# A change to a kernel

A Trainium2 kernel in raw Bass. Each change is traced through the code before it is run; then its result is given, and at the end why.

## The inputs

From the reference program:

~~~python
kernel_name = 'mk_adj_resnorm_d1_adj_r2_b0c785'
_drawn_inputs = setup_inputs
def setup_inputs(seed: int=0):
    np.random.seed(seed)
    _w = jnp.asarray
    def _rec_inputs():
        import jax
        import jax.numpy as jnp
        _gk = jax.random.key(seed)
        x = -0.0005207 + 1.001 * jax.random.normal(jax.random.fold_in(_gk, 1), (4096, 128), jnp.float32)
        _a = jax.random.bernoulli(jax.random.fold_in(_gk, 2), 0.00390625, (4096, 4096))
        _a = jnp.logical_or(_a, jnp.swapaxes(_a, -1, -2))
        _a = jnp.logical_or(_a, jnp.eye(4096, dtype=bool))
        adj = _a.astype(jnp.int32)
        return (x, adj)
    x, adj = _rec_inputs()
    def _L0_gnn_setup():
        import jax, jax.numpy as jnp
        import numpy as np
        N = 4096
        IN_CH = 128
        HID = 128
        NEG_INF = -1000000000.0
        key = jax.random.key(seed)
        ks = jax.random.split(key, 7)
        inlayer = jax.random.normal(ks[0], (N, IN_CH), dtype=jnp.float32)
        adj_mat = jax.random.randint(ks[1], (N, N), 0, 2, dtype=jnp.int32)
        s0 = (6.0 / (IN_CH + HID)) ** 0.5
        s1 = (6.0 / (HID + 1)) ** 0.5
        W = jax.random.uniform(ks[2], (HID, IN_CH), jnp.float32, -s0, s0)
        w1 = jax.random.uniform(ks[3], (1, HID), jnp.float32, -s1, s1)
        b1 = jax.random.uniform(ks[4], (1,), jnp.float32, -s1, s1)
        w2 = jax.random.uniform(ks[5], (1, HID), jnp.float32, -s1, s1)
        b2 = jax.random.uniform(ks[6], (1,), jnp.float32, -s1, s1)
        return {'inlayer': inlayer, 'adj_mat': adj_mat, 'W': W, 'w1': w1, 'b1': b1, 'w2': w2, 'b2': b2}
    _L0_gnn_all = _L0_gnn_setup()
    _L0_gnn_in = {k: v for k, v in _L0_gnn_all.items() if k in ('W', 'w1', 'b1', 'w2', 'b2')}
    del _L0_gnn_all
    return {'x': x, 'adj': adj, 'L0_gnn_W': _L0_gnn_in['W'], 'L0_gnn_w1': _L0_gnn_in['w1'], 'L0_gnn_b1': _L0_gnn_in['b1'], 'L0_gnn_w2': _L0_gnn_in['w2'], 'L0_gnn_b2': _L0_gnn_in['b2']}
def setup_inputs(seed=0):
    import zlib
    import numpy as np
    out = dict(_drawn_inputs(seed))
    spreads = {}
    factors = {}
    for name, (base, spread) in spreads.items():
        noise = np.random.default_rng([zlib.crc32(name.encode()), seed]).standard_normal(out[name].shape)
        drawn = base * np.exp(spread * noise) if base else spread * noise
        out[name] = jnp.asarray(drawn.astype(out[name].dtype))
    for name, factor in factors.items():
        out[name] = (out[name] * factor).astype(out[name].dtype)
    return out
~~~

## The kernel

This version passes the check below. Parts that the changes do not touch are left out, as marked.

~~~python
from contextlib import ExitStack
import concourse.bass as bass
from concourse import mybir
ALU = mybir.AluOpType
ACT = mybir.ActivationFunctionType
F32 = mybir.dt.float32
F16 = mybir.dt.float16
BF16 = mybir.dt.bfloat16
FP8 = mybir.dt.float8e5
I32 = mybir.dt.int32
U32 = mybir.dt.uint32
I8 = mybir.dt.int8
AX_X = mybir.AxisListType.X
P = 128
SQ = 32
# ... lines 16 to 18 left out
SCALE = 64.0
LOW = 2048.0
# ... lines 21 to 23 left out
X_MAX = 510.0
X_MIN = 0.25
# ... lines 26 to 28 left out
def gat_kernel(nc, x, adj, W, w1, b1, w2, b2, out):
    N, D = x.shape
    NT = N // P
    QT = 4
    NQ = NT // QT
    A = P // SQ
    JA = N // A
    NK = JA // SQ
    KB = 4
    NB = NK // KB
    G = P // SQ
    DV = D + 1
    BCH = 4
    CN = NK // BCH
    NXB = NK // KB
    TB = G * JA
    adj_v = adj.rearrange("(t s g) (a c) -> t a s g c", s=SQ, g=G, a=A)
    x_cols = x.rearrange("(a b r k) d -> a r b (k d)", a=A, b=NB, r=SQ)
# ... lines 47 to 49 left out
    with ExitStack() as ctx:
        def sb(name, shape, dt):
            return ctx.enter_context(nc.sbuf_tensor(name, shape, dt))
        def sem(name):
            return ctx.enter_context(nc.semaphore(name))
        nat = sb("nat", [P, QT, TB], I32)
        mn = sb("mn", [P, 2, TB], I8)
        sgn = sb("sgn", [P, QT, TB], I8)
        msk = sb("msk", [P, QT, 2, TB], I8)
        bt = sb("bt", [P, 2, NK * 2 * DV], F16)
# ... lines 60 to 66 stand in the diff
        ybuf = post.rearrange("p s m c d -> p (s m c d)")[:, 0:NK * D].rearrange("p (h n d) -> p h n d", h=BCH, n=CN)
        mn_w = [mn[:, i].bitcast(U32) for i in range(2)]
        sgn_w = [sgn[:, i].bitcast(U32) for i in range(QT)]
        turned = [msk[:, i, 1].bitcast(U32) for i in range(QT)]
        plus_w = [msk[:, i, 0].bitcast(U32) for i in range(QT)]
        mask_f = [[msk[:, i, m].bitcast(FP8).rearrange("p (b i k) -> p b k i", b=NB, k=KB) for m in range(2)]
                  for i in range(QT)]
# ... lines 74 to 87 stand in the diff
        f1s = sb("f1s", [P, A, NK], F32)
        alike = sb("alike", [P, P], F32)
# ... lines 90 to 96 stand in the diff
        rng = sb("rng", [P, 4], F32)
        flag = sb("flag", [P, 1], I32)
        nF2 = sb("nF2", [P, 1], F32)
# ... lines 100 to 105 stand in the diff
        ac = sb("ac", [P, 2, NT], F32)
        xt8 = sb("xt8", [P, NB], F32)
        xt1 = sb("xt1", [P, 1], F32)
        xeps = sb("xeps", [P, DV], F32)
        ntot = sb("ntot", [P, QT, DV], F32)
        rec = sb("rec", [P, QT], F32)
        bns = sb("bns", [P, 2, QT, 6], F32)
        mv = sb("mv", [P, 2, QT, 2], F32)
# ... lines 114 to 118 left out
        rec_l, vpe_l, rstd_l, nmr_l = (own[:, i] for i in range(4))
        gnmax = sb("gnmax", [P, 1], F32)
        gden = sb("gden", [P, 1], F32)
        ps = ctx.enter_context(nc.psum_tensor("ps", [P, 8, 512], F32))
        STAT_BANK = (3, 7)
        FIRST = 2
        F2_PE = (0, 2)
        F2_AT = (FIRST * KB, NK - FIRST * KB)
# ... lines 127 to 133 stand in the diff
        ident_zero = sem("ident_zero")
        same_step = sem("same_step")
        consts_ready = sem("consts_ready")
        pick_ready = sem("pick_ready")
# ... lines 138 to 144 stand in the diff
        w12_ready = sem("w12_ready")
        x_turned = sem("x_turned")
        xT_ready = sem("xT_ready")
        f1_made = sem("f1_made")
        f1s_ready = sem("f1s_ready")
        alike_ready = sem("alike_ready")
# ... lines 151 to 157 stand in the diff
        diag_ready = sem("diag_ready")
        gst_made = sem("gst_made")
        gst_ready = sem("gst_ready")
        nF2_ready = sem("nF2_ready")
        rng_step = sem("rng_step")
        exp_ready = sem("exp_ready")
        cs_ready = [sem(f"cs_ready{m}") for m in range(2)]
        den_hi = [sem(f"den_hi{m}") for m in range(2)]
        den_ready = [sem(f"den_ready{m}") for m in range(2)]
# ... lines 167 to 171 left out
        hi_ready = [sem(f"hi_ready{m}") for m in range(2)]
# ... lines 173 to 217 left out
        def xl_chunk(h):
            return xl.rearrange("p (n d) -> p n d", n=NK)[:, h * CN:(h + 1) * CN, :]
# ... lines 220 to 227 left out
        def load_x(eng, a, h):
            bs = slice(h * NB // BCH, (h + 1) * NB // BCH)
            eng.dma_start(xl[a * SQ:(a + 1) * SQ, :].rearrange("r (b n) -> r b n", b=NB)[:, bs],
                          x_cols[a][:, bs]).then_inc(xl_in[h], 16)
# ... lines 232 to 234 left out
        def store_last(eng, c, w, g):
            eng.dma_start(out_g[NQ - 1, g][:, c:c + w],
                          post[g * SQ:(g + 1) * SQ, 1, 0, c:c + w, 0:D]).then_inc(last_stored, 16)
        @block.sync
        def _(sp):
            def load_near(t, c):
                for a in range(A // 2):
# ... lines 242 to 246 left out
            sp.dma_start(wsb[:, :], W).then_inc(w_in, 16)
            for h in range(BCH):
                for a in range(A // 2):
# ... lines 250 to 255 left out
            with sp.If(go):
# ... lines 257 to 268 left out
                for i, (c, w) in enumerate(((0, 2), (2, 1))):
# ... lines 270 to 278 left out
            with sp.Else():
                for c in range(QT):
                    sp.wait_ge(nat_in[c], 16 * A * (2 if c < AHEAD else 1))
# ... lines 282 to 290 left out
                                         ybt[g * SQ:(g + 1) * SQ, 1, 0, :]).then_inc(g_stored, 16)
                        sp.wait_ge(g_stored, 16 * G * (QT * q + c + 1))
                        apart(sp)
            sp.nop()
        @block.gpsimd
        def _(pool):
            pool.memset(ident[:, :], 0.0).then_inc(ident_zero, 1)
            pool.memset(ones[:, :], 1.0)
# ... lines 299 to 304 stand in the diff
            pool.wait_ge(same_step, 1)
            pool.affine_select(out=same[:, :], in_=same[:, :], compare_op=ALU.is_ge, fill=0.0, base=0,
                               pattern=[[-SQ, A], [0, SQ]], channel_multiplier=1).then_inc(same_step, 1)
# ... lines 308 to 313 stand in the diff
                pool.dma_start(xn[g * SQ:(g + 1) * SQ, :, :], x_g[g]).then_inc(xn_in, 16)
            pool.wait_ge(f1n_ready, G)
            pool.wait_ge(gst_ready, 2)
            pool.tensor_scalar(gsum[:, :], f1n[:, :], gst[:, 0:1], None, ALU.add).then_inc(row_step, 1)
            pool.tensor_scalar(ea[:, 1, :], f1n[:, :], NEG_SLOPE, None, ALU.mult).then_inc(row_step, 1)
            pool.wait_ge(row_step, 2)
            pool.tensor_scalar(mrow[:, :], gsum[:, :], 0.0, NEG_SLOPE, ALU.min, ALU.mult).then_inc(row_step, 1)
            pool.tensor_scalar(ea[:, 0, :], gsum[:, :], 0.0, None, ALU.max).then_inc(row_step, 1)
            pool.wait_ge(row_step, 4)
            pool.tensor_tensor(mrow[:, :], mrow[:, :], ea[:, 0, :], ALU.add).then_inc(row_step, 1)
            pool.wait_ge(row_step, 5)
            pool.tensor_tensor(ea[:, 0, :], gsum[:, :], mrow[:, :], ALU.subtract)
            pool.tensor_tensor(ea[:, 1, :], ea[:, 1, :], mrow[:, :], ALU.subtract).then_inc(ea_ready, 1)
            pool.tensor_tensor(rng[:, 0:1], gst[:, 0:1], gst[:, 1:2], ALU.add).then_inc(rng_step, 1)
            pool.tensor_scalar(rng[:, 1:2], gst[:, 0:1], gst[:, 1:2], None, ALU.max).then_inc(rng_step, 1)
# ... lines 329 to 336 stand in the diff
            pool.wait_ge(rng_step, 8)
            pool.tensor_tensor(rng[:, 0:1], rng[:, 0:1], rng[:, 1:2], ALU.mult).then_inc(rng_step, 1)
            pool.wait_ge(rng_step, 9)
            pool.tensor_scalar(flag[:, :], rng[:, 0:1], rng[:, 2:3], None, ALU.mult).then_inc(flag_ready, 1)
            go = fast(pool)
            with pool.If(go):
                def rows(q, s):
                    pool.wait_ge(mv_ready, q + 1)
                    apart(pool)
                    pool.tensor_scalar(nmr[:, s], mv[:, s, :, 0], -1.0, None, ALU.mult)
                    pool.tensor_scalar(vpe[:, :], mv[:, s, :, 1], EPS, None, ALU.add).then_inc(pool_step, 1)
# ... lines 348 to 350 left out
                    pool.tensor_tensor(nmr[:, s], nmr[:, s], rstd[:, s], ALU.mult).then_inc(rstd_ready, 1)
# ... lines 352 to 362 left out
                for i, (c, w) in enumerate(((0, 2), (2, 1), (3, 1))):
# ... lines 364 to 366 left out
                    if c < QT - 1:
                        pool.tensor_scalar(nmr_l[:, c:c + w], mv[:, 1, c:c + w, 0], -1.0, None,
                                           ALU.mult).then_inc(last_scale_step, 1)
                        pool.wait_ge(last_scale_step, 2 * i + 1)
                        pool.wait_ge(last_rstd_ready, i + 1)
                        pool.tensor_tensor(nmr_l[:, c:c + w], nmr_l[:, c:c + w], rstd_l[:, c:c + w],
                                           ALU.mult).then_inc(last_scale_step, 1)
            with pool.Else():
                with pool.Fori(0, NT) as t:
                    pool.wait_ge(mv_ready, t + 1)
                    apart(pool)
                    pool.tensor_scalar(vpe[:, 0:1], mv[:, 0, 0, 1:2], EPS, None, ALU.add).then_inc(pool_step, 1)
                    pool.wait_ge(pool_step, t + 1)
                    pool.tensor_tensor(rstd[:, 0, 0:1], vpe[:, 0:1], mhalf[:, 0:1], ALU.pow).then_inc(g_rstd, 1)
            pool.nop()
        @block.scalar
# ... lines 383 to 390 stand in the diff
                if h == 1:
                    act.wait_ge(consts_ready, 1)
                    act.activation(ac[:, 0, 0:1], ones[:, 0:1], ACT.Copy)
            def load_far(t, c):
                for a in range(A // 2, A):
                    load_part(act, t, c, a)
            def signs(t, c, between=None):
                for g in range(G):
                    ins = act.activation(sgn[:, c, g * JA:(g + 1) * JA], f2b[:, :], ACT.Sign,
                                         bias=nf1l[:, bass.ds(G * t + g, 1)], scale=-1.0)
                    if g == 1 and between:
                        between()
                ins.then_inc(sign_ready, 1)
            def xT_out(b):
# ... lines 405 to 416 stand in the diff
                act.activation(btv[m][:, :, D], src[:, :], ACT.Copy, scale=SCALE).then_inc(den_hi[m], 1)
            def scale_act(h):
                act.wait_ge(cs_ready[0], 1)
                act.wait_ge(table_ready[1], h + 1)
                for i in range(CN):
                    ins = act.activation(ybuf[:, h, i], xl_chunk(h)[:, i], ACT.Copy,
                                         scale=cs[:, 0, h * CN + i:h * CN + i + 1])
                ins.then_inc(y_act, 1)
            def rows_out():
                act.wait_ge(nf1_made, 2)
                for g in range(G):
                    rows = slice(g * SQ, (g + 1) * SQ)
                    act.activation(f1n[rows, :], ps[rows, 6, 128:256].rearrange("p (t g) -> p t g", g=G)[:, :, g],
                                   ACT.Copy, scale=-1.0).then_inc(f1n_ready, 1)
                act.activation(nf1l[:, FIRST * KB:], ps[:, 6, 128 + FIRST * KB:256], ACT.Copy).then_inc(nf1l_ready, 1)
                act.wait_ge(xsum_made, 1)
                act.activation(xeps[:, 0:D], ps[:, 0, 0:D], ACT.Copy, scale=LOW * TINY / N).then_inc(xeps_ready, 1)
            def split_x(m, h):
                if m == 0 and h < 2:
# ... lines 436 to 441 stand in the diff
                               scale=1.0 / LOW).then_inc(hi_ready[m], 1)
# ... lines 443 to 458 stand in the diff
            signs(0, 0, between=lambda: xT_out(5))
            load_far(3, 3)
            split_x(1, 0)
            xT_out(6)
            act.wait_ge(nF2_ready, 1)
            act.activation(be[:, :], f2l[:, :], ACT.Exp, bias=nF2[:, 0:1]).then_inc(exp_ready, 1)
            scales(0, be)
            split_x(1, 1)
# ... lines 467 to 475 stand in the diff
            act.wait_ge(cast_done, 2)
            load_far(QT + 1, 1)
            scale_act(1)
            split_x(0, 1)
            split_x(0, 2)
            split_x(0, 3)
            act.wait_ge(nf1l_ready, 2)
# ... lines 483 to 490 left out
            act.activation(ac[:, 0, :], ac[:, 0, :], ACT.Copy, scale=0.5).then_inc(rows_ready, 1)
            go = fast(act)
            with act.If(go):
# ... lines 494 to 499 left out
                def evacuate(q, s, c):
# ... lines 501 to 503 left out
                    for m in range(2):
                        ins = act.activation(post[:, s, m, c, :], ps[:, 2 * c + m, 0:2 * DV], ACT.Copy,
                                             scale=ac[:, m, bass.ds(QT * q + c, 1)])
                    ins.then_inc(sums_out, 1)
                def normalise(q, s):
                    act.wait_ge(rstd_ready, q + 1)
                    for c in range(QT):
                        ins = act.activation(ybt[:, s, c, :], ybt[:, s, c, :], ACT.Identity,
                                             bias=nmr[:, s, c:c + 1], scale=rstd[:, s, c:c + 1])
                    ins.then_inc(out_ready, 1)
# ... lines 514 to 537 left out
                def evacuate_minus(c):
                    t = NT - QT + c
                    act.wait_ge(minus_made, t - EARLY + 1)
                    act.activation(post[:, 1, 1, c, :], ps[:, 2 * c + 1, 0:2 * DV], ACT.Copy,
                                   scale=ac[:, 1, t:t + 1]).then_inc(sums_out, 1)
                def normalise_last(i, c, w):
                    act.wait_ge(last_scale_step, 2 * (i + 1))
                    for k in range(c, c + w):
                        rows = post[:, 1, 0, k, 0:D]
                        ins = act.activation(rows, rows, ACT.Identity, bias=nmr_l[:, k:k + 1],
                                             scale=rstd_l[:, k:k + 1])
                    ins.then_inc(last_ready, 1)
# ... lines 550 to 557 left out
                for g in range(G // 2, G):
                    store_last(act, QT - 1, 1, g)
            with act.Else():
                P_nat = sgn[:, :].rearrange("p t n -> p (t n)").bitcast(F32)
                with act.Fori(0, NT) as t:
                    act.wait_ge(g_max_ready, t + 1)
                    act.activation(P_nat, P_nat, ACT.Exp, bias=gnmax[:, 0:1],
                                   accum_out=gden[:, 0:1]).then_inc(g_exp_ready, 1)
# ... lines 566 to 582 stand in the diff
                              ).then_inc(f2b_ready, 1)
            def spread_f1(part, n0, n1, bank, at):
                w = n1 - n0
                dve.wait_ge(f1_made, part + 1)
                dve.scalar_tensor_tensor(out=f1s[:, :, n0:n1],
                                         in0=ps[:, bank, None, at:at + w].to_broadcast([P, A, w]),
                                         scalar=b12[:, 0:1],
                                         in1=same.rearrange("p (a s) -> p a s", a=A)[:, :, 0:1].to_broadcast([P, A, w]),
                                         op0=ALU.add, op1=ALU.mult).then_inc(f1s_ready, 1)
            def stat_max(j, c0, c1):
                w = c1 - c0
                dve.wait_ge(stat_turned, j + 1)
                dve.tensor_reduce(stmax[0:w, j:j + 1], ps[0:w, STAT_BANK[j], P:2 * P], AX_X,
                                  ALU.max).then_inc(stmax_ready, 1)
                dve.wait_ge(stmax_ready, j + 1)
                dve.tensor_scalar(stdiag[0:w, c0:c1], ident[0:w, 0:w], stmax[0:w, j:j + 1], None,
                                  ALU.mult).then_inc(diag_ready, 1)
            def stat_out(j, c0, c1):
                dve.wait_ge(gst_made, j + 1)
                dve.tensor_copy(gst[:, c0:c1], ps[:, STAT_BANK[j], 64 + c0:64 + c1]).then_inc(gst_ready, 1)
                dve.wait_ge(gst_ready, j + 1)
            def scale_x(m, h):
                part = slice(h * CN, (h + 1) * CN)
                dve.tensor_tensor(ybuf[:, h], xl_chunk(h), cs[:, m, part, None].to_broadcast([P, CN, D]),
                                  ALU.mult).then_inc(y_ready[m], 1)
            def low_x(m, h):
                part = slice(h * CN, (h + 1) * CN)
# ... lines 610 to 619 stand in the diff
            def combine(t, c):
                dve.wait_ge(cast_done, t + 1)
                dve.wait_ge(sign_ready, t + 1)
                dve.scalar_tensor_tensor(out=mn_w[c % 2], in0=sgn_w[c], scalar=MINUS, in1=mn_w[c % 2],
                                         op0=ALU.bitwise_xor, op1=ALU.bitwise_and).then_inc(comb_done, 1)
            def turn(t, c):
                dve.wait_ge(comb_done, t + 1)
                if not (isinstance(t, int) and t < QT):
# ... lines 628 to 632 left out
                dve.tensor_scalar(plus_w[c], turned[c], PLUS, 1, ALU.bitwise_and,
                                  ALU.logical_shift_right).then_inc(plus_ready, 1)
            dve.wait_ge(consts_ready, 1)
            dve.tensor_reduce(pick[:, :], ident.rearrange("p (a r) -> p r a", a=A), AX_X,
                              ALU.add).then_inc(pick_ready, 1)
            dve.wait_ge(pick_ready, 1)
            dve.tensor_scalar(alike.rearrange("p (c s) -> p c s", c=A), pick[:, None, :].to_broadcast([P, A, SQ]),
                              -1.0, None, ALU.mult).then_inc(alike_ready, 1)
# ... lines 641 to 665 stand in the diff
            dve.wait_ge(cs_ready[1], 1)
            scale_x(1, 0)
            stat_max(0, 0, 2)
            scale_x(1, 1)
# ... lines 670 to 696 stand in the diff
            plus(0, 0)
            low_x(0, 0)
            plus(1, 1)
            stat_out(1, 2, 4)
            low_x(0, 1)
            low_x(0, 2)
            low_x(0, 3)
            cast(2, 2, 0)
# ... lines 705 to 708 left out
            cast(3, 3, 0)
# ... lines 710 to 714 left out
            with dve.If(go):
                def pair(u, q, h):
                    for t, c in [(2 * u + i, 2 * h + i) for i in range(2)]:
                        cast(t, c, q)
# ... lines 719 to 721 left out
                def moments(q, s):
# ... lines 723 to 726 left out
                    dve.tensor_tensor(post[:, s, 0], post[:, s, 0], post[:, s, 1], ALU.add).then_inc(sums_added, 1)
                    dve.wait_ge(sums_added, q + 1)
                    dve.tensor_tensor(post[:, s, 1, :, 0:DV], post[:, s, 0, :, DV:2 * DV],
                                      xeps[:, None, :].to_broadcast([P, QT, DV]), ALU.add).then_inc(low_lifted, 1)
                    dve.wait_ge(low_lifted, q + 1)
                    dve.scalar_tensor_tensor(out=ntot[:, :, :], in0=post[:, s, 1, :, 0:DV], scalar=1.0 / LOW,
                                             in1=post[:, s, 0, :, 0:DV], op0=ALU.mult,
                                             op1=ALU.add).then_inc(total_ready, 1)
                    dve.wait_ge(total_ready, q + 1)
                    dve.reciprocal(rec[:, :], ntot[:, :, D]).then_inc(rec_ready, 1)
# ... lines 737 to 740 left out
                    for c in range(QT):
                        dve.scalar_tensor_tensor(out=ybt[:, s, c, :], in0=ntot[:, c, 0:D], scalar=rec[:, c:c + 1],
                                                 in1=xn[:, bass.ds(QT * q + c, 1), :].rearrange("p o d -> p (o d)"),
                                                 op0=ALU.mult, op1=ALU.add).then_inc(y_done, 1)
# ... lines 745 to 749 left out
                    for c in range(QT):
                        ins = dve.bn_aggr(mv[:, s, c, :], bns[:, s, c, :])
                    ins.then_inc(mv_ready, 1)
# ... lines 753 to 765 left out
                def step(ins):
                    nonlocal steps
                    steps += 1
                    ins.then_inc(last_step, 1)
                def finish(c, w):
                    total, rows = post[:, s, 1, c:c + w, DV:2 * DV], post[:, s, 0, c:c + w, 0:D]
                    step(dve.scalar_tensor_tensor(out=total, in0=low_part(c, w), scalar=1.0 / LOW,
                                                  in1=post[:, s, 0, c:c + w, 0:DV], op0=ALU.mult, op1=ALU.add))
                    dve.wait_ge(last_step, steps)
                    step(dve.reciprocal(rec_l[:, c:c + w], total[:, :, D]))
                    dve.wait_ge(last_step, steps)
                    for i in range(w):
                        step(dve.scalar_tensor_tensor(out=rows[:, i], in0=total[:, i, 0:D],
                                                      scalar=rec_l[:, c + i:c + i + 1], in1=xn[:, QT * q + c + i, :],
                                                      op0=ALU.mult, op1=ALU.add))
# ... lines 781 to 787 left out
                    dve.tensor_scalar(vpe_l[:, c:c + w], mv[:, s, c:c + w, 1], EPS, None,
                                      ALU.add).then_inc(last_var_ready, 1)
                def low_part(c, w):
                    return post[:, s, 1, c:c + w, 0:DV] if c == 0 else post[:, s, 0, c:c + w, DV:2 * DV]
                def lift(c):
                    dve.wait_ge(sums_out, QT * q + c + 1)
                    low = post[:, s, 1, c, DV:2 * DV]
                    step(dve.tensor_tensor(low, low, xeps[:, :], ALU.add))
                def join(c):
# ... lines 797 to 799 left out
                    step(dve.scalar_tensor_tensor(out=post[:, s, 0, c], in0=ps[:, 2 * c, 0:2 * DV],
                                                  scalar=ac[:, 0, t:t + 1], in1=post[:, s, 1, c], op0=ALU.mult,
                                                  op1=ALU.add))
# ... lines 803 to 806 left out
                step(dve.tensor_tensor(post[:, s, 0, 0:2], post[:, s, 0, 0:2], post[:, s, 1, 0:2], ALU.add))
                dve.wait_ge(last_step, steps)
                step(dve.tensor_tensor(post[:, s, 1, 0:2, 0:DV], post[:, s, 0, 0:2, DV:2 * DV],
                                       xeps[:, None, :].to_broadcast([P, 2, DV]), ALU.add))
# ... lines 811 to 819 left out
                rows = post[:, s, 0, QT - 1, 0:D]
                dve.tensor_scalar(rows, rows, mv[:, s, QT - 1, 0:1], rstd_l[:, QT - 1:QT], ALU.subtract,
                                  ALU.mult).then_inc(tile_ready, 1)
            with dve.Else():
                f2r = bt[:, 0].bitcast(F32)[:, 0:N]
                z = bt[:, 1].bitcast(F32)[:, 0:N]
# ... lines 826 to 829 left out
                for j in range(2 * A):
                    dve.wait_ge(g_f2_made, j + 1)
                    dve.tensor_copy(f2r[:, j * 512:(j + 1) * 512].rearrange("p (t g s) -> p t g s", g=G, s=SQ),
                                    ps[:, j % 2, :].rearrange("p (t s g) -> p t g s", g=G, s=SQ)).then_inc(g_f2_ready, 1)
                dve.wait_ge(g_f2_ready, 2 * A)
                dve.wait_ge(xn_in, 16 * G)
                STEPS = 7
                with dve.Fori(0, NT) as t:
                    dve.tensor_scalar(z, f2r, f1n[:, bass.ds(t, 1)], None, ALU.add).then_inc(g_step, 1)
                    dve.wait_ge(g_step, STEPS * t + 1)
                    dve.scalar_tensor_tensor(out=z, in0=z, scalar=NEG_SLOPE, in1=z, op0=ALU.mult,
# ... lines 841 to 846 left out
                    dve.scalar_tensor_tensor(out=s_nat, in0=s_nat, scalar=NEG_INF, in1=z, op0=ALU.mult,
                                             op1=ALU.add).then_inc(g_step, 1)
                    dve.wait_ge(g_step, STEPS * t + 4)
                    dve.tensor_reduce(gnmax[:, 0:1], s_nat, AX_X, ALU.max, negate=True).then_inc(g_max_ready, 1)
                    for j in range(NXB):
                        dve.wait_ge(g_turned, NXB * t + j + 1)
                        dve.tensor_copy(pT[:, j * 512:(j + 1) * 512], ps[:, j % 2, :]).then_inc(g_pt_ready, 1)
# ... lines 854 to 856 left out
                    dve.scalar_tensor_tensor(out=ybt[:, 0, 0, :], in0=ps[:, 2, 0:D], scalar=rec[:, 0:1],
                                             in1=xn[:, bass.ds(t, 1), :].rearrange("p o d -> p (o d)"),
                                             op0=ALU.mult, op1=ALU.add).then_inc(g_step, 1)
# ... lines 860 to 866 left out
                    dve.tensor_scalar(ybt[:, 1, 0, :], ybt[:, 0, 0, :], mv[:, 0, 0, 0:1], rstd[:, 0, 0:1],
                                      ALU.subtract, ALU.mult).then_inc(g_out_ready, 1)
            dve.nop()
        @block.tensor
        def _(pe):
            def turn_stats(j, c0, c1):
                pe.wait_ge(stat_ready, j + 1)
                pe.transpose(ps[0:c1 - c0, STAT_BANK[j], P:2 * P], stat[:, c0:c1],
                             ident[:, :]).then_inc(stat_turned, 1)
            def widen_stats(j, c0, c1):
                pe.wait_ge(diag_ready, j + 1)
                pe.matmul(ps[:, STAT_BANK[j], 64 + c0:64 + c1], ones[0:c1 - c0, :], stdiag[0:c1 - c0, c0:c1],
                          start=True, stop=True).then_inc(gst_made, 1)
            def turn_x(b):
                pe.wait_ge(xl_in[b // 2], 16 * A)
                if b >= 2:
                    pe.wait_ge(xT_ready, b - 1)
                for k in range(KB):
                    n = b * KB + k
                    ins = pe.transpose(ps[:, 4 + b % 2, k * P:(k + 1) * P], xl[:, n * D:(n + 1) * D], ident[:, :])
                ins.then_inc(x_turned, 1)
            def f1_columns(b):
                pe.wait_ge(xT_ready, b + 1)
                bank, n0, apart_by = (0, 0, F2_AT[0]) if b < FIRST else (7, FIRST * KB, F2_AT[1])
                for k in range(KB):
                    n = b * KB + k
                    if b in F2_PE:
                        to, v = ps[:, bank, n - n0:n - n0 + apart_by + 1:apart_by], vsb[:, D:D + 2]
                    else:
                        to, v = ps[:, bank, n - n0:n - n0 + 1], vsb[:, D:D + 1]
                    ins = pe.matmul(to, xT[:, n * P:(n + 1) * P], v, start=True, stop=True)
                if b == F2_PE[-1]:
                    ins.then_inc(f2_made, 1)
                if b in (FIRST - 1, NB - 1):
                    ins.then_inc(f1_made, 1)
            pe.wait_ge(consts_ready, 1)
            pe.wait_ge(w12_in, 32)
            pe.transpose(ps[:, 7, 256:258], wrow[:, :], ident[0:2, 0:2]).then_inc(w12_made, 1)
# ... lines 905 to 913 stand in the diff
            f1_columns(0)
# ... lines 915 to 920 stand in the diff
            pe.matmul(ps[:, 6, 384:384 + FIRST * KB], alike[:, :], f1s[:, 0, 0:FIRST * KB], start=True,
                      stop=True).then_inc(nf1_made, 1)
# ... lines 923 to 930 stand in the diff
            turn_x(7)
            f1_columns(6)
            f1_columns(7)
            def edge_sums(c, m, n0=0, n1=NK):
                for n in range(n0, n1):
                    ins = pe.matmul(ps[:, 2 * c + m, 0:2 * DV], mask_f[c][m][:, n // KB, n % KB, :], btv[m][:, n, :],
                                    start=(n == 0), stop=(n == NK - 1))
                return ins
# ... lines 939 to 944 stand in the diff
                    ins = chunk_sums(t, 0, h)
                    if h == BCH - 1:
                        ins.then_inc(sums_made, 1)
            pe.wait_ge(turn_done, 1)
# ... lines 949 to 954 stand in the diff
                      stop=True).then_inc(nf1_made, 1)
            pe.wait_ge(xt1_ready, 1)
# ... lines 957 to 962 stand in the diff
            pe.wait_ge(turn_done, 2)
            edge_sums(1, 1, 0, NK // 2)
            widen_stats(1, 2, 4)
            edge_sums(1, 1, NK // 2, NK)
            pe.wait_ge(den_ready[0], 1)
            pe.wait_ge(xeps_ready, 1)
            for h in range(BCH):
# ... lines 970 to 973 left out
            for h in range(BCH):
# ... lines 975 to 979 left out
            for h in range(BCH):
# ... lines 981 to 994 left out
            with pe.Else():
                P_nat = sgn[:, :].rearrange("p t n -> p (t n)").bitcast(F32)
                pT = msk[:, 0:2].rearrange("p t m n -> p (t m n)").bitcast(F32)
                for j in range(2 * A):
# ... lines 999 to 1001 left out
                    pe.matmul(ps[:, j % 2, :], ident[:, a * SQ:a * SQ + 1].to_broadcast([P, P]),
                              f2b[:, half * 512:(half + 1) * 512], start=True, stop=True).then_inc(g_f2_made, 1)
                pe.wait_ge(g_f2_ready, 2 * A)
                pe.wait_ge(xn_in, 16 * G)
                with pe.Fori(0, NT) as t:
                    pe.wait_ge(g_exp_ready, t + 1)
                    for j in range(NXB):
                        if j >= 2:
                            pe.wait_ge(g_pt_ready, NXB * t + j - 1)
                        for k in range(KB):
                            n = j * KB + k
                            ins = pe.transpose(ps[:, j % 2, k * P:(k + 1) * P], P_nat[:, n * P:(n + 1) * P], ident[:, :])
                        ins.then_inc(g_turned, 1)
                    pe.wait_ge(g_pt_ready, NXB * t + NXB)
                    for n in range(NK):
                        ins = pe.matmul(ps[:, 2, 0:D], pT[:, n * P:(n + 1) * P], xn[:, n, :],
                                        start=(n == 0), stop=(n == NK - 1))
                    ins.then_inc(g_sum_made, 1)
# ... lines 1020 to 1035 left out
~~~

## The check

Each version is built for the chip and then run in the instruction-level simulator with its race detector on. The run must end, and the outputs must be finite and agree with the reference within bounds. A version can fail by a data race, a semaphore race, a deadlock, NaN or inf, wrong values, a read of memory that it has not written, or a refusal by the build. The simulator fills memory that was never written with NaN and refuses most reads of bytes that still belong to an earlier tile.

## Change 1, to the kernel above

~~~diff
--- before.py
+++ after.py
@@ -60,7 +60,7 @@
         post = sb("post", [P, 2, 2, QT, 2 * DV], F32)
         xn = sb("xn", [P, NT, D], F32)
         ybt = sb("ybt", [P, 2, QT, D], F32)
-        junk = sb("junk", [P, CN * D], BF16)
+        junk = sb("junk", [P, KB * D], BF16)
         xl = msk[:, 2:4].rearrange("p t m n -> p (t m n)").bitcast(F32)
         xT = xn.rearrange("p t d -> p (t d)")
         xv = sgn[:, :].rearrange("p t n -> p (t n)").bitcast(F32)
@@ -74,14 +74,13 @@
         btv = [bt[:, m].rearrange("p (n d) -> p n d", n=NK) for m in range(2)]
         wsb = sb("wsb", [P, D], F32)
         w12 = sb("w12", [P, 2], F32)
-        brow = sb("brow", [1, 2], F32)
-        vsb = sb("vsb", [P, D + 4], F32)
-        b12 = vsb[:, D + 2:D + 4]
+        brow = sb("brow", [2, 1], F32)
+        b12 = sb("b12", [P, 1], F32)
+        vsb = sb("vsb", [P, D + 2], F32)
         ident = sb("ident", [P, P], F32)
         ones = sb("ones", [P, P], F32)
         same = sb("same", [P, P], F32)
         pick = sb("pick", [P, SQ], F32)
-        f2raw = sb("f2raw", [P, NK], F32)
         f2l = sb("f2l", [P, NK], F32)
         f2b = sb("f2b", [P, JA], F32)
         wrow = sb("wrow", [2, P], F32)
@@ -90,7 +89,6 @@
         nf1l = sb("nf1l", [P, A * NK], F32)
         f1n = sb("f1n", [P, NT], F32)
         stat = sb("stat", [P, 4], F32)
-        squares = sb("squares", [P, BCH], F32)
         stmax = sb("stmax", [2, 2], F32)
         stdiag = sb("stdiag", [2, 4], F32)
         gst = sb("gst", [P, 4], F32)
@@ -100,6 +98,7 @@
         be = sb("be", [P, NK], F32)
         de = sb("de", [P, NK], F32)
         cs = sb("cs", [P, 2, NK], F32)
+        dlow = sb("dlow", [P, 2, NK], F32)
         gsum = sb("gsum", [P, NT], F32)
         mrow = sb("mrow", [P, NT], F32)
         ea = sb("ea", [P, 2, NT], F32)
@@ -127,7 +126,13 @@
         w_in = sem("w_in")
         w12_in = sem("w12_in")
         brow_in = sem("brow_in")
+        b12_made = sem("b12_made")
+        b12_ready = sem("b12_ready")
         f2_made = sem("f2_made")
+        f2l_act = sem("f2l_act")
+        gram_made = sem("gram_made")
+        den_step = sem("den_step")
+        y1_act = sem("y1_act")
         xl_in = [sem(f"xl_in{i}") for i in range(BCH)]
         xn_in = sem("xn_in")
         nat_in = [sem(f"nat_in{i}") for i in range(QT)]
@@ -138,7 +143,6 @@
         v_made = sem("v_made")
         vsb_ready = sem("vsb_ready")
         xv_ready = sem("xv_ready")
-        f2raw_ready = sem("f2raw_ready")
         f2l_ready = sem("f2l_ready")
         f2b_ready = sem("f2b_ready")
         w12_made = sem("w12_made")
@@ -151,7 +155,6 @@
         nf1_made = sem("nf1_made")
         nf1l_ready = sem("nf1l_ready")
         f1n_ready = sem("f1n_ready")
-        squares_ready = sem("squares_ready")
         stat_ready = sem("stat_ready")
         stat_turned = sem("stat_turned")
         stmax_ready = sem("stmax_ready")
@@ -299,6 +302,8 @@
             pool.wait_ge(ident_zero, 1)
             pool.affine_select(out=ident[:, :], in_=ident[:, :], compare_op=ALU.not_equal, fill=1.0,
                                base=0, pattern=[[-1, P]], channel_multiplier=1).then_inc(consts_ready, 1)
+            pool.dma_start(brow[0:1, :], b1.partition_broadcast(1)).then_inc(brow_in, 16)
+            pool.dma_start(brow[1:2, :], b2.partition_broadcast(1)).then_inc(brow_in, 16)
             pool.memset(same[:, :], 1.0).then_inc(same_step, 1)
             pool.memset(mhalf[:, :], -0.5)
             pool.memset(xeps[:, D:DV], LOW * TINY)
@@ -308,6 +313,12 @@
             pool.wait_ge(same_step, 2)
             pool.affine_select(out=same[:, :], in_=same[:, :], compare_op=ALU.is_ge, fill=0.0, base=SQ - 1,
                                pattern=[[SQ, A], [0, SQ]], channel_multiplier=-1).then_inc(consts_ready, 1)
+            for i, m in enumerate((1, 0)):
+                pool.wait_ge(den_hi[m], 1)
+                pool.tensor_scalar(dlow[:, m], btv[m][:, :, D], -LOW, None, ALU.mult).then_inc(den_step, 1)
+                pool.wait_ge(den_step, i + 1)
+                pool.wait_ge(cs_ready[m], 1)
+                pool.tensor_tensor(btv[m][:, :, DV + D], dlow[:, m], cs[:, m, :], ALU.add).then_inc(den_ready[m], 1)
             pool.wait_ge(f1_made, 2)
             pool.wait_ge(cast_done, 2)
             for g in range(G):
@@ -329,8 +340,8 @@
             pool.wait_ge(rng_step, 2)
             pool.tensor_tensor(rng[:, 1:2], rng[:, 1:2], gst[:, 2:3], ALU.add).then_inc(rng_step, 1)
             pool.tensor_scalar(rng[:, 0:1], rng[:, 0:1], F2_SPAN, None, ALU.is_le).then_inc(rng_step, 1)
-            pool.tensor_scalar(rng[:, 2:3], gst[:, 3:4], X_MAX ** 2, None, ALU.is_le).then_inc(rng_step, 1)
-            pool.tensor_scalar(rng[:, 3:4], gst[:, 3:4], X_MIN ** 2 * NK * D, None, ALU.is_ge).then_inc(rng_step, 1)
+            pool.tensor_scalar(rng[:, 2:3], gst[:, 3:4], (SCALE * X_MAX) ** 2, None, ALU.is_le).then_inc(rng_step, 1)
+            pool.tensor_scalar(rng[:, 3:4], gst[:, 3:4], (SCALE * X_MIN) ** 2 * N, None, ALU.is_ge).then_inc(rng_step, 1)
             pool.wait_ge(rng_step, 6)
             pool.tensor_scalar(rng[:, 1:2], rng[:, 1:2], F_ABS, None, ALU.is_le).then_inc(rng_step, 1)
             pool.tensor_tensor(rng[:, 2:3], rng[:, 2:3], rng[:, 3:4], ALU.mult).then_inc(rng_step, 1)
@@ -383,8 +394,6 @@
         def _(act):
             act.dma_start(wrow[0:1, :], w1).then_inc(w12_in, 16)
             act.dma_start(wrow[1:2, :], w2).then_inc(w12_in, 16)
-            act.dma_start(brow[:, 0:1], b1.partition_broadcast(1)).then_inc(brow_in, 16)
-            act.dma_start(brow[:, 1:2], b2.partition_broadcast(1)).then_inc(brow_in, 16)
             for h in range(BCH):
                 for a in range(A // 2, A):
                     load_x(act, a, h)
@@ -405,12 +414,23 @@
                 act.wait_ge(x_turned, b + 1)
                 act.activation(xT[:, b * 512:(b + 1) * 512], ps[:, 4 + b % 2, :], ACT.Copy,
                                accum_out=xt8[:, b:b + 1]).then_inc(xT_ready, 1)
-            def square(h):
-                act.wait_ge(xl_in[h], 16 * A)
-                if h:
-                    act.wait_ge(squares_ready, h)
-                act.activation(junk[:, :], xl[:, h * CN * D:(h + 1) * CN * D], ACT.Square,
-                               accum_out=squares[:, h:h + 1]).then_inc(squares_ready, 1)
+            def f2_copy(i):
+                b = F2_PE[i]
+                bank, at = (0, F2_AT[0] + b * KB) if b < FIRST else (7, F2_AT[1] + (b - FIRST) * KB)
+                act.wait_ge(f1_made if b < FIRST else f2_made, 1)
+                act.activation(f2l[:, b * KB:(b + 1) * KB], ps[:, bank, at:at + KB], ACT.Copy).then_inc(f2l_act, 1)
+            def f2_sums(n0, n1):
+                act.wait_ge(xv_ready, 3)
+                for n in range(n0, n1):
+                    ins = act.activation(junk[:, (n - n0) * D:(n - n0 + 1) * D], xv[:, n * D:(n + 1) * D], ACT.Copy,
+                                         accum_out=f2l[:, n:n + 1])
+                ins.then_inc(f2l_act, 1)
+            def scale_first(n0, n1):
+                act.wait_ge(cs_ready[1], 1)
+                for n in range(n0, n1):
+                    h, i = n // CN, n % CN
+                    ins = act.activation(ybuf[:, h, i], xl_chunk(h)[:, i], ACT.Copy, scale=cs[:, 1, n:n + 1])
+                ins.then_inc(y1_act, 1)
             def scales(m, src):
                 act.wait_ge(exp_ready, 2 - m)
                 act.activation(cs[:, m, :], src[:, :], ACT.Copy, scale=SCALE * LOW).then_inc(cs_ready[m], 1)
@@ -436,6 +456,8 @@
                     act.wait_ge(y_act, h + 1)
                 elif m == 0:
                     act.wait_ge(y_ready[0], h - 1)
+                elif h == BCH - 1:
+                    act.wait_ge(y1_act, 2)
                 else:
                     act.wait_ge(y_ready[1], h + 1)
                 act.activation(btv[m][:, h * CN:(h + 1) * CN, 0:D], ybuf[:, h], ACT.Copy,
@@ -443,16 +465,20 @@
             xT_out(0)
             load_far(0, 0)
             xT_out(1)
-            square(0)
             load_far(1, 1)
             xT_out(2)
-            square(1)
+            f2_copy(0)
+            f2_sums(2 * CN, 2 * CN + KB)
+            f2_copy(1)
             load_far(2, 2)
-            xT_out(3)
+            act.wait_ge(b12_made, 1)
+            act.activation(b12[:, :], ps[:, 6, D + 2:D + 3], ACT.Copy).then_inc(b12_ready, 1)
             act.wait_ge(f2l_ready, 4)
+            act.wait_ge(f2l_act, 3)
             act.activation(de[:, :], f2l[:, :], ACT.Exp, scale=NEG_SLOPE).then_inc(exp_ready, 1)
             scales(1, de)
-            square(2)
+            xT_out(3)
+            scale_first(3 * CN, 3 * CN + KB)
             xT_out(4)
             act.wait_ge(f2b_ready, 1)
             act.wait_ge(nf1l_ready, 1)
@@ -467,9 +493,9 @@
             act.wait_ge(cast_done, 1)
             load_far(QT, 0)
             xT_out(7)
+            scale_first(3 * CN + KB, NK)
             split_x(1, 2)
             signs(1, 1, between=lambda: split_x(1, 3))
-            square(3)
             rows_out()
             scale_act(0)
             split_x(0, 0)
@@ -566,17 +592,16 @@
             act.nop()
         @block.vector
         def _(dve):
-            def f2_products(i, n0, n1):
+            def f2_products(i, n0, n1, s0=None):
                 w = n1 - n0
+                s0 = n0 if s0 is None else s0
                 dve.wait_ge(xl_in[n0 // CN], 16 * A)
                 dve.tensor_tensor(xv.rearrange("p (n d) -> p n d", n=NK)[:, n0:n1, :],
                                   xl.rearrange("p (n d) -> p n d", n=NK)[:, n0:n1, :],
                                   vsb[:, None, 0:D].to_broadcast([P, w, D]), ALU.mult).then_inc(xv_ready, 1)
                 dve.wait_ge(xv_ready, i + 1)
-                dve.tensor_reduce(f2raw[:, n0:n1], xv.rearrange("p (n d) -> p n d", n=NK)[:, n0:n1, :], AX_X,
-                                  ALU.add).then_inc(f2raw_ready, 1)
-            def f2_biased(src, n0, n1):
-                dve.tensor_scalar(f2l[:, n0:n1], src, b12[:, 1:2], None, ALU.add).then_inc(f2l_ready, 1)
+                dve.tensor_reduce(f2l[:, s0:n1], xv.rearrange("p (n d) -> p n d", n=NK)[:, s0:n1, :], AX_X,
+                                  ALU.add).then_inc(f2l_ready, 1)
             def f2_rows():
                 dve.transpose(f2b.rearrange("p (b r k) -> p b k r", r=SQ, k=KB),
                               f2l.rearrange("p (b k o) -> p b k o", k=KB, o=1).to_broadcast([P, NB, KB, SQ])
@@ -610,10 +635,6 @@
                 dve.wait_ge(hi_ready[m], h + 1)
                 dve.scalar_tensor_tensor(out=btv[m][:, part, DV:DV + D], in0=btv[m][:, part, 0:D], scalar=-LOW,
                                          in1=ybuf[:, h], op0=ALU.mult, op1=ALU.add).then_inc(table_ready[m], 1)
-            def low_den(m):
-                dve.wait_ge(den_hi[m], 1)
-                dve.scalar_tensor_tensor(out=btv[m][:, :, DV + D], in0=btv[m][:, :, D], scalar=-LOW, in1=cs[:, m, :],
-                                         op0=ALU.mult, op1=ALU.add).then_inc(den_ready[m], 1)
             def cast(t, c, q):
                 dve.wait_ge(nat_in[c], 16 * A * (q + 1))
                 dve.tensor_scalar(mn[:, c % 2], nat[:, c], 0, EDGE, ALU.is_gt, ALU.mult).then_inc(cast_done, 1)
@@ -641,25 +662,19 @@
             dve.wait_ge(w12_made, 1)
             dve.tensor_copy(w12[:, :], ps[:, 7, 256:258]).then_inc(w12_ready, 1)
             dve.wait_ge(v_made, 1)
-            dve.tensor_copy(vsb[:, :], ps[:, 6, 0:D + 4]).then_inc(vsb_ready, 1)
+            dve.tensor_copy(vsb[:, :], ps[:, 6, 0:D + 2]).then_inc(vsb_ready, 1)
             dve.wait_ge(vsb_ready, 1)
             f2_products(0, KB, 2 * KB)
             f2_products(1, 3 * KB, 4 * KB)
-            f2_products(2, 2 * CN, 3 * CN)
-            dve.wait_ge(f1_made, 1)
-            f2_biased(ps[:, 0, F2_AT[0]:F2_AT[0] + KB], 0, KB)
-            dve.wait_ge(f2raw_ready, 1)
-            f2_biased(f2raw[:, KB:2 * KB], KB, 2 * KB)
-            dve.wait_ge(consts_ready, 2)
-            spread_f1(0, 0, FIRST * KB, 0, 0)
+            f2_products(2, 2 * CN, 3 * CN, 2 * CN + KB)
             f2_products(3, 3 * CN, 4 * CN)
-            dve.wait_ge(f2_made, 1)
-            f2_biased(ps[:, 7, F2_AT[1]:F2_AT[1] + KB], 2 * KB, 3 * KB)
-            dve.wait_ge(f2raw_ready, 4)
-            f2_biased(f2raw[:, 3 * KB:], 3 * KB, NK)
             dve.wait_ge(f2l_ready, 4)
+            dve.wait_ge(f2l_act, 3)
             dve.tensor_reduce(stat[:, 0:1], f2l[:, :], AX_X, ALU.max)
             dve.tensor_reduce(stat[:, 1:2], f2l[:, :], AX_X, ALU.min, negate=True).then_inc(stat_ready, 1)
+            dve.wait_ge(consts_ready, 2)
+            dve.wait_ge(b12_ready, 1)
+            spread_f1(0, 0, FIRST * KB, 0, 0)
             f2_rows()
             dve.wait_ge(nf1_made, 1)
             dve.tensor_copy(nf1l[:, 0:FIRST * KB], ps[:, 6, 384:384 + FIRST * KB]).then_inc(nf1l_ready, 1)
@@ -670,27 +685,24 @@
             stat_out(0, 0, 2)
             dve.tensor_scalar(nF2[:, :], gst[:, 0:1], -1.0, None, ALU.mult).then_inc(nF2_ready, 1)
             cast(0, 0, 0)
-            low_den(1)
             combine(0, 0)
             low_x(1, 0)
             turn(0, 0)
             scale_x(1, 2)
             low_x(1, 1)
-            scale_x(1, 3)
             low_x(1, 2)
             spread_f1(1, FIRST * KB, NK, 7, 0)
             dve.wait_ge(xT_ready, NB)
             dve.tensor_reduce(xt1[:, :], xt8[:, :], AX_X, ALU.add).then_inc(xt1_ready, 1)
+            cast(1, 1, 0)
             low_x(1, 3)
-            cast(1, 1, 0)
             combine(1, 1)
             dve.wait_ge(f1n_ready, G)
             dve.tensor_reduce(stat[:, 2:3], f1n[:, :], AX_X, ALU.max, apply_absolute_value=True)
-            dve.wait_ge(squares_ready, BCH)
-            dve.tensor_reduce(stat[:, 3:4], squares[:, :], AX_X, ALU.add).then_inc(stat_ready, 1)
+            dve.wait_ge(gram_made, 1)
+            dve.tensor_reduce(stat[:, 3:4], ps[:, 4, 0:D], AX_X, ALU.max).then_inc(stat_ready, 1)
             turn(1, 1)
             dve.wait_ge(cs_ready[0], 1)
-            low_den(0)
             scale_x(0, 2)
             stat_max(1, 2, 4)
             scale_x(0, 3)
@@ -905,9 +917,7 @@
             pe.wait_ge(w12_ready, 1)
             pe.wait_ge(w_in, 16)
             pe.matmul(ps[:, 6, 0:D], w12[:, 1:2].to_broadcast([P, P]), wsb[:, :], start=True, stop=True)
-            pe.matmul(ps[:, 6, D:D + 2], wsb[:, :], w12[:, :], start=True, stop=True)
-            pe.wait_ge(brow_in, 32)
-            pe.matmul(ps[:, 6, D + 2:D + 4], ones[0:1, :], brow[:, :], start=True, stop=True).then_inc(v_made, 1)
+            pe.matmul(ps[:, 6, D:D + 2], wsb[:, :], w12[:, :], start=True, stop=True).then_inc(v_made, 1)
             turn_x(0)
             turn_x(1)
             pe.wait_ge(vsb_ready, 1)
@@ -915,6 +925,8 @@
             turn_x(2)
             f1_columns(1)
             f1_columns(2)
+            pe.wait_ge(brow_in, 32)
+            pe.matmul(ps[:, 6, D + 2:D + 3], ones[0:2, :], brow[:, :], start=True, stop=True).then_inc(b12_made, 1)
             turn_x(3)
             pe.wait_ge(alike_ready, 1)
             pe.wait_ge(f1s_ready, 1)
@@ -923,8 +935,8 @@
             turn_x(4)
             turn_stats(0, 0, 2)
             f1_columns(3)
+            turn_x(5)
             widen_stats(0, 0, 2)
-            turn_x(5)
             f1_columns(4)
             turn_x(6)
             f1_columns(5)
@@ -939,6 +951,12 @@
             def chunk_sums(t, m, h):
                 pe.wait_ge(table_ready[m], h + 1)
                 return edge_sums(t, m, h * CN, (h + 1) * CN)
+            def gram(h):
+                pe.wait_ge(hi_ready[1], h + 1)
+                for n in range(h * CN, (h + 1) * CN):
+                    ins = pe.matmul(ps[:, 4, 0:D], btv[1][:, n, 0:D], btv[1][:, n, 0:D], start=(n == 0),
+                                    stop=(n == NK - 1))
+                return ins
             def plus_sums(h, tiles):
                 for t in tiles:
                     pe.wait_ge(plus_ready, t + 1)
@@ -949,6 +967,8 @@
             pe.wait_ge(den_ready[1], 1)
             chunk_sums(0, 1, 0)
             chunk_sums(0, 1, 1)
+            gram(0)
+            gram(1)
             pe.wait_ge(f1s_ready, 2)
             pe.wait_ge(nf1l_ready, 1)
             pe.matmul(ps[:, 6, 128:256], alike[:, :], f1s.rearrange("p a n -> p (a n)"), start=True,
@@ -957,6 +977,8 @@
             pe.matmul(ps[:, 0, 0:D], xt1[:, 0:1].to_broadcast([P, P]), ident[:, :], start=True,
                       stop=True).then_inc(xsum_made, 1)
             chunk_sums(0, 1, 2)
+            gram(2)
+            gram(3).then_inc(gram_made, 1)
             chunk_sums(0, 1, 3)
             turn_stats(1, 2, 4)
             pe.wait_ge(gst_ready, 1)
~~~

### Trace

1. Hunks, in order.
- `junk` shrinks to [P, 512] bf16.
- `brow` becomes [2,1], `b12` its own [P,1] tensor, `vsb` is D+2 wide; `f2raw` and `squares` go; `dlow` [P,2,32] comes.
- New semaphores `b12_made`, `b12_ready`, `f2l_act`, `gram_made`, `den_step`, `y1_act`.
- Pool: two `brow` DMAs; the `low_den` work in two steps through `dlow`; range thresholds rescaled.
- Act: `f2_copy`, `f2_sums`, `scale_first` replace `square`; `split_x(1,3)` waits on `y1_act`; `b12` copied from bank 6; `xT_out(3)` moves later.
- DVE: `f2_products` reduces straight into `f2l`, unbiased; `spread_f1(0)` moves later; `scale_x(1,3)` and `low_den` go; `stat[:,3]` comes from bank 4.
- PE: bias matmul moves and sums b1+b2; `turn_x(5)` goes before `widen_stats(0)`; `gram` accumulates in bank 4.

2. Constants: NT=32, A=4, JA=1024, NK=32, NB=8, CN=8, DV=129, F2_AT=(8,24).

3. Is `f2l` fully written? DVE writes columns 4:8, 12:16, 20:24 (`s0 = 2*CN+KB`), 24:32, four increments of `f2l_ready`. Act writes 0:4 from bank 0 columns 8:12, 16:20 by `accum_out`, 8:12 from bank 7 columns 24:28, three increments of `f2l_act`. `f1_columns(0)` writes columns n and n+8 of bank 0, `f1_columns(2)` columns 0..3 and 24..27 of bank 7, which match. All 32 columns are covered, and both readers wait `f2l_ready` 4 and `f2l_act` 3.

4. Values. f2 loses b2 and `b12[:,0:1]` now holds b1+b2, from `ones[0:2,:]` against `brow` [2,1], so f1+f2 is unchanged. `btv[1]` hi holds about SCALE·de·x, so the Gram diagonal is compared with (64·0.25)²·4096 ≈ 1.05e6 and (64·510)² ≈ 1.07e9. With de of order 1, 4096 rows give about 4096·4096 = 1.7e7, inside both bounds, and the fast path stays selected.

5. `xv` aliases `sgn`. `f2_sums` reads `xv` columns 16..19 after `xv_ready` 3, the third product. `signs` on Act overwrites `sgn` only after Act's own wait `f2l_act` 3, and after `f2l_ready` 4 for the DVE reduces. The four activations write disjoint `junk` slices, 4·128 = 512 elements, within the shape.

6. Bank 0. Act `f2_copy(0)` reads it after `f1_made` 1, raised by `f1_columns(1)`, the last early PE write there. DVE `spread_f1(0)` reads it after `f2l_act` 3, so the two readers do not overlap. The `xsum` matmul follows `xt1_ready`, later still.

7. Bank 7. The Trainium skill page "PSUM — Partial Sum Buffer" says two engines on one bank and quadrant collide even at disjoint columns. Act `f2_copy(1)` reads bank 7 after `f2_made`. Is the next PE write, `f1_columns(3)`, held off? It waits `xT_ready` 4, from `xT_out(3)`, which Act issues after `act.wait_ge(f2l_act, 3)`. That wait closes it.

8. Bank 6, in PE order: v matmuls; DVE copy, `vsb_ready`; `pe.wait_ge(vsb_ready, 1)`; bias matmul to column 130; Act copy after `b12_made`. The nf1 matmul to columns 384:392 waits `f1s_ready` 1, from `spread_f1(0)`, which follows `dve.wait_ge(b12_ready, 1)`. Act's read is therefore finished first. `ones` is covered by `consts_ready` 1 as before, `brow` by `brow_in` 32, the full count of both DMAs.

9. Does moving `xT_out(3)` close a cycle? PE order: `f1_columns(2)` needs `xT_ready` 3, bias matmul, `turn_x(3)` needs 2, nf1 matmul needs DVE's spread, which needs `b12_ready` and `f2l_act` 3, both raised before `xT_out(3)`. `turn_x(4)` needs 3, `turn_stats(0)`, `f1_columns(3)` needs 4, `turn_x(5)` needs 4 and reuses bank 5 after its reader. Act `xT_out(4)` needs `x_turned` 5, available. `signs(0,0)` needs `f2b_ready`, `nf1l_ready` 1; `xT_out(5)` needs `turn_x(5)`, issued before `widen_stats(0)`. `xT_out(6)` needs `turn_x(6)`, behind `widen_stats(0)` waiting `diag_ready` 1 from `stat_max(0)`, which needs only `cs_ready[1]` and `stat_turned`. No cycle forms.

10. `ybuf[:,3]`. Act `scale_first` writes n=24..27, then 28..31, raising `y1_act` to 2; `split_x(1,3)` waits for 2. `y_ready[1]` now reaches 3, and `split_x(1,h)` for h=0..2 waits 1..3. `low_x(1,3)` reads it after `hi_ready[1]` 4, which follows `y1_act` 2. DVE `scale_x(0,3)` overwrites it later on the same queue as `low_x(1,3)`, with waits between, including `stat_max(1)`'s `stmax_ready` on a later DVE instruction. `xl` chunk 3 has landed: `cs_ready[1]` follows `f2l_ready` 4, which follows `xl_in[3]` 64. `ybuf` in `post` has no earlier writer among the printed lines.

11. Pool den steps. Trip i=0, m=1: wait `den_hi[1]` 1, write `dlow[:,1]`, wait `den_step` 1, wait `cs_ready[1]`, write column DV+D=257 of `btv[1]`. Trip i=1, m=0: the same with `den_step` 2. Both are SBUF operands; fp32 plus fp16 gives fp16, and −2048·64·de ≈ 1e5 fits fp32 `dlow`. Column 257 is disjoint from columns 0:128 and 129:257 written by Act and DVE. `den_hi[0]` comes from `scales(0, be)`, behind `nF2_ready`, which needs nothing from Pool beyond `consts_ready` 2 and the two `brow` DMAs, all issued earlier. The later `xn` load is only delayed.

12. Bank 4 and `gram`. Last transpose there is `turn_x(6)`, read by `xT_out(6)`; `f1_columns(6)` waits `xT_ready` 7 before any `gram`. `start` is set at n=0 only, and no other matmul writes bank 4 between `gram(0)` and `gram(3)`; the statistics use banks 3 and 7, nf1 bank 6, `xsum` bank 0, `chunk_sums(0,1)` bank 1. Operands are fp16 [128,128] slices, after `hi_ready[1]` h+1.

13. Does `gram(3)` deadlock? It needs `hi_ready[1]` 4 from `split_x(1,3)` inside `signs(1,1)`, before `rows_out`. Act's earlier `cast_done` 1 and `y_ready[1]` 3 come from DVE before `spread_f1(1)`. DVE: `low_x(1,3)`, `combine(1,1)` needs `sign_ready` 2, `f1n_ready` needs `nf1_made` 2, issued after `gram(1)` and `f1s_ready` 2. Then `gram_made` follows `xt1_ready`, `chunk_sums(0,1,2)` and `gram(2)`, all fed earlier. The chain resolves.

14. Is DVE's read of bank 4 finished before tile 2's plus sums write bank 4 (2·2+0)? PE runs `turn_stats(1,2,4)`, waiting `stat_ready` 2, raised by that very reduce; later bank 4 matmuls sit behind that wait. The Else path uses banks 0 to 2.

15. Removed waits. `square` carried `xl_in[h]` for Act; step 10 covers its replacement. `squares_ready` gated overwriting of `xl` only through `stat`; Act's last `xl` reads are unchanged. `dve.wait_ge(f2_made, 1)` served a read now on Act. The bodies of `turn`, `load_part` and the later PE sums are partly left out.

16. No printed line yields a certain fault. The riskiest new accesses are Act's read of bank 7 against `f1_columns(3)`, closed by `act.wait_ge(f2l_act, 3)` ahead of `xT_out(3)`, and DVE's read of bank 4, closed by `pe.wait_ge(stat_ready, j + 1)`. A residual chance lies in a race hidden in the omitted lines. The version should pass.

Verdict before the run: it passes the check (chance of passing: 77 in 100).

### Result

The version passed the check. It also gave the right result on a Trainium2 chip.

## Why change 1 passed

A near version failed with a data race:

~~~text
PsumBankConflict: PSUM bank conflict (core 0): PE WRITE(ps) and the earlier Activation READ(ps) both use PSUM bank 0, partitions 0-31, and nothing orders them: the earlier instruction is Activation instruction #16 and engine PE is only synchronized with Activation instructions through #15.
Prior Instruction I-712 : ACT Activation wait:S[f2_made]>=1 out=[dt.float32@f2l_set:[[32, 128], [1, 4]]] in=[dt.float32@ps_set+8:[[4096, 128], [1, 4]], 0, 1, 0] func=ActivationFunctionType.Copy  update:S[f2l_act]++1
[cut]
~~~

From that version to this one:

~~~diff
--- before.py
+++ after.py
@@ -418,5 +418,5 @@
                 b = F2_PE[i]
                 bank, at = (0, F2_AT[0] + b * KB) if b < FIRST else (7, F2_AT[1] + (b - FIRST) * KB)
-                act.wait_ge(f2_made, i + 1)
+                act.wait_ge(f1_made if b < FIRST else f2_made, 1)
                 act.activation(f2l[:, b * KB:(b + 1) * KB], ps[:, bank, at:at + KB], ACT.Copy).then_inc(f2l_act, 1)
             def f2_sums(n0, n1):
@@ -466,7 +466,7 @@
             load_far(0, 0)
             xT_out(1)
-            f2_copy(0)
             load_far(1, 1)
             xT_out(2)
+            f2_copy(0)
             f2_sums(2 * CN, 2 * CN + KB)
             f2_copy(1)
@@ -908,5 +908,5 @@
                         to, v = ps[:, bank, n - n0:n - n0 + 1], vsb[:, D:D + 1]
                     ins = pe.matmul(to, xT[:, n * P:(n + 1) * P], v, start=True, stop=True)
-                if b in F2_PE:
+                if b == F2_PE[-1]:
                     ins.then_inc(f2_made, 1)
                 if b in (FIRST - 1, NB - 1):
~~~

The most exposed new access is Act's `f2_copy(0)`, which reads PSUM bank 0 at columns 8:12. PE writes that bank twice early on: `f1_columns(0)` fills columns 0:4 and 8:12, and `f1_columns(1)` fills columns 4:8. The Trainium skill page "PSUM — Partial Sum Buffer" states the rule: two engines on one bank and quadrant collide even at disjoint columns.

The line `act.wait_ge(f1_made if b < FIRST else f2_made, 1)` keeps it right. `f1_made` first rises on the last matmul of `f1_columns(1)`, and matmuls complete in order, so both writes are done before the read.

The near version waited `f2_made` ≥ 1, raised under `if b in F2_PE` after `f1_columns(0)` alone, and issued `f2_copy(0)` right after `xT_out(1)`. The message names that copy, I-712, reading `ps_set+8`, against a PE write to bank 0 synchronised only through Activation #15. The write is cut from the message, but the code fixes it as `f1_columns(1)`: its wait `xT_ready` 2 ends at `xT_out(1)`, one instruction before the copy, and every later PE write to bank 0 follows waits on later Activation instructions.

With `if b == F2_PE[-1]`, `f2_made` ≥ 1 now means `f1_columns(2)`, which `f2_copy(1)` needs for bank 7. The earlier kernel read columns 8:12 of bank 0 on DVE behind the same `dve.wait_ge(f1_made, 1)`.

The trace in hindsight. Step 6 decided it: `f2_copy(0)` waits `f1_made` 1, raised by the last early write to bank 0. Step 16 ranked banks 7 and 4 as riskier; the near version broke at bank 0.

Step 11 is false in "fp32 plus fp16 gives fp16": `dlow` and `cs` are both F32, and the fp16 operands are the `btv` columns.

Steps 4 (de of order 1), 10, 14 and 15 rested on a guess or left-out lines. The race detector found nothing in the omitted lines, and the chip run was right.

To carry over. When a PSUM read moves to another engine or to an earlier point, list every matmul that writes that bank, not only those columns, and every read or write of that bank by the other engines, and check that the read is ordered after the last earlier one of each engine and that the next one of each waits for the read.
